# Start-up of the attention phase: issuing queue of the stacked-key DMAs for the first two groups, and where the tensor engine waits for the late fills

A Trainium2 kernel in raw Bass, reviewed for correctness before it was run.

## The reference

~~~python
import numpy as np
import jax
import jax.numpy as jnp
def _softmax(x, axis=-1):
    return jax.nn.softmax(x, axis=axis)
def _gelu(x):
    return jax.nn.gelu(x, approximate=True)
def _silu(x):
    return jax.nn.silu(x)
def _sigmoid(x):
    return jax.nn.sigmoid(x)
def _layernorm(x, axis=-1, eps=1e-05):
    m = jnp.mean(x, axis=axis, keepdims=True)
    v = jnp.var(x, axis=axis, keepdims=True)
    return (x - m) / jnp.sqrt(v + eps)
def _scatter_add(tgt, idx, src, axis=0):
    return tgt.at[idx].add(src)
def _segment_sum(src, seg, n):
    return jax.ops.segment_sum(src, seg, n)
kernel_name = 'mk_pixart_resid_d1_seqx_r4_c5c29e'
def setup_inputs(seed: int=0):
    np.random.seed(seed)
    _w = jnp.asarray
    def _rec_inputs():
        import jax
        import jax.numpy as jnp
        _rk = jax.random.key(seed)
        x = -0.0002928 + 1 * jax.random.normal(jax.random.fold_in(_rk, 1), (8, 256, 512), jnp.float32)
        _lenS = 256 - jax.random.randint(jax.random.fold_in(_rk, 7), (8,), 0, max(1, 256 // 4) + 1, jnp.int32)
        _lenS2 = 256 - jax.random.randint(jax.random.fold_in(_rk, 8), (8,), 0, max(1, 256 // 4) + 1, jnp.int32)
        _ctx_2048P = jax.random.normal(jax.random.fold_in(_rk, 11), (8, 16, 512), jnp.float32)
        _ctx_2048c = jax.random.dirichlet(jax.random.fold_in(_rk, 511), 0.3 * jnp.ones((16,), jnp.float32), (8, 256))
        _ctx_2048t = jnp.einsum('bsk,bkd->bsd', _ctx_2048c, _ctx_2048P)
        _ctx_2048t = _ctx_2048t * jax.lax.rsqrt(jnp.mean(jnp.square(_ctx_2048t)) + 1e-12) * 0.953939
        ctx_2048 = -1.39393e-06 + 0.999914 * (_ctx_2048t + 0.3 * jax.random.normal(jax.random.fold_in(_rk, 611), (8, 256, 512), jnp.float32))
        itok_B_779_1933 = jax.random.randint(jax.random.fold_in(_rk, 12), (8,), 779, 1934, jnp.int32)
        return (x, ctx_2048, itok_B_779_1933)
    x, ctx_2048, itok_B_779_1933 = _rec_inputs()
    def _L0_xcond_setup():
        import jax, jax.numpy as jnp
        import numpy as np
        NUM_HEADS = 8
        HEAD_DIM = 64
        AVG_K_LENGTH = 20
        SCALE = 1.0 / (HEAD_DIM ** 0.5 * float(np.log(AVG_K_LENGTH)))
        key = jax.random.key(seed)
        k1, k2, k3, k4 = jax.random.split(key, 4)
        B, HD, LQ, LK = (4, NUM_HEADS * HEAD_DIM, 512, 512)
        q = jax.random.normal(k1, (B, HD, LQ), dtype=jnp.float32)
        k = jax.random.normal(k2, (B, HD, LK), dtype=jnp.float32)
        v = jax.random.normal(k3, (B, HD, LK), dtype=jnp.float32)
        k_length = jax.random.randint(k4, (B,), 128, LK + 1, dtype=jnp.int32)
        return {'q': q, 'k': k, 'v': v, 'k_length': k_length}
    _L0_xcond_all = _L0_xcond_setup()
    _L0_xcond_in = {k: v for k, v in _L0_xcond_all.items() if k in ()}
    del _L0_xcond_all
    def _L0_ffn_setup():
        import jax, jax.numpy as jnp
        import numpy as np
        from jax import lax
        DIM = 512
        E = 8
        K = 2
        RANK = 32
        CAP_FACTOR = 1.25
        def gelu(x):
            return jax.nn.gelu(x, approximate=False)
        def _moe_forward(x, gate_w, w1, b1, w2, b2, wd, wu, sw1, sb1, sw2, sb2, swd, swu):
            B, S, D = x.shape
            T = B * S
            cap = max(1, int(T * CAP_FACTOR / E))
            xt = x.reshape(T, D)
            logits = xt @ gate_w
            probs_full = jax.nn.softmax(logits, axis=-1)
            top_p, top_i = lax.top_k(probs_full, K)
            out = jnp.zeros_like(xt)
            for k in range(K):
                e = top_i[:, k]
                w = top_p[:, k]
                onehot = jax.nn.one_hot(e, E, dtype=jnp.int32)
                pos_all = jnp.cumsum(onehot, axis=0) - 1
                pos = jnp.take_along_axis(pos_all, e[:, None], axis=1)[:, 0]
                keep = pos < cap
                pos_c = jnp.where(keep, pos, cap)
                buf = jnp.zeros((E, cap, D), x.dtype).at[e, pos_c].set(xt * keep[:, None].astype(x.dtype), mode='drop')
                h = gelu(jnp.einsum('ecd,edf->ecf', buf, w1) + b1[:, None, :])
                y = jnp.einsum('ecf,efd->ecd', h, w2) + b2[:, None, :]
                a = jnp.einsum('ecr,erd->ecd', gelu(jnp.einsum('ecd,edr->ecr', buf, wd)), wu)
                y = y + a
                tok = y[e, jnp.minimum(pos_c, cap - 1)]
                out = out + tok * keep[:, None].astype(x.dtype) * w[:, None]
            sh = gelu(xt @ sw1 + sb1) @ sw2 + sb2
            sh = sh + gelu(xt @ swd) @ swu
            out = out + 0.2 * sh
            return out.reshape(B, S, D)
        key = jax.random.key(seed)
        ks = jax.random.split(key, 16)
        s = 0.02
        d, h = (DIM, 4 * DIM)
        inp = {'x': jax.random.normal(ks[0], (4, 512, d), dtype=jnp.float32), 'gate_w': jax.random.normal(ks[1], (d, E), dtype=jnp.float32) * s, 'w1': jax.random.normal(ks[2], (E, d, h), dtype=jnp.float32) * s, 'b1': jnp.zeros((E, h), dtype=jnp.float32), 'w2': jax.random.normal(ks[3], (E, h, d), dtype=jnp.float32) * s, 'b2': jnp.zeros((E, d), dtype=jnp.float32), 'wd': jax.random.normal(ks[4], (E, d, RANK), dtype=jnp.float32) * s, 'wu': jax.random.normal(ks[5], (E, RANK, d), dtype=jnp.float32) * s, 'sw1': jax.random.normal(ks[6], (d, h), dtype=jnp.float32) * s, 'sb1': jnp.zeros((h,), dtype=jnp.float32), 'sw2': jax.random.normal(ks[7], (h, d), dtype=jnp.float32) * s, 'sb2': jnp.zeros((d,), dtype=jnp.float32), 'swd': jax.random.normal(ks[8], (d, RANK), dtype=jnp.float32) * s, 'swu': jax.random.normal(ks[9], (RANK, d), dtype=jnp.float32) * s}
        return inp
    _L0_ffn_all = _L0_ffn_setup()
    _L0_ffn_in = {k: v for k, v in _L0_ffn_all.items() if k in ('gate_w', 'w1', 'b1', 'w2', 'b2', 'wd', 'wu', 'sw1', 'sb1', 'sw2', 'sb2', 'swd', 'swu')}
    del _L0_ffn_all
    return {'x': x, 'ctx_2048': ctx_2048, 'itok_B_779_1933': itok_B_779_1933, 'L0_ffn_gate_w': _L0_ffn_in['gate_w'], 'L0_ffn_w1': _L0_ffn_in['w1'], 'L0_ffn_b1': _L0_ffn_in['b1'], 'L0_ffn_w2': _L0_ffn_in['w2'], 'L0_ffn_b2': _L0_ffn_in['b2'], 'L0_ffn_wd': _L0_ffn_in['wd'], 'L0_ffn_wu': _L0_ffn_in['wu'], 'L0_ffn_sw1': _L0_ffn_in['sw1'], 'L0_ffn_sb1': _L0_ffn_in['sb1'], 'L0_ffn_sw2': _L0_ffn_in['sw2'], 'L0_ffn_sb2': _L0_ffn_in['sb2'], 'L0_ffn_swd': _L0_ffn_in['swd'], 'L0_ffn_swu': _L0_ffn_in['swu']}
def reference(x, ctx_2048, itok_B_779_1933, L0_ffn_gate_w, L0_ffn_w1, L0_ffn_b1, L0_ffn_w2, L0_ffn_b2, L0_ffn_wd, L0_ffn_wu, L0_ffn_sw1, L0_ffn_sb1, L0_ffn_sw2, L0_ffn_sb2, L0_ffn_swd, L0_ffn_swu):
    import jax
    import jax.numpy as jnp
    def _L0_xcond_ref(q, k, v, k_length):
        import jax, jax.numpy as jnp
        import numpy as np
        NUM_HEADS = 8
        HEAD_DIM = 64
        AVG_K_LENGTH = 20
        SCALE = 1.0 / (HEAD_DIM ** 0.5 * float(np.log(AVG_K_LENGTH)))
        b, hd, lq = q.shape
        lk = k.shape[-1]
        d = hd // NUM_HEADS
        qh = q.reshape(b, NUM_HEADS, d, lq)
        kh = k.reshape(b, NUM_HEADS, d, lk)
        vh = v.reshape(b, NUM_HEADS, d, lk)
        s = SCALE * jnp.log(k_length.astype(jnp.float32))[:, None, None, None]
        attn = jnp.einsum('bhdq,bhdk->bhqk', qh, kh)
        attn = jax.nn.softmax(s * attn, axis=-1)
        out = jnp.einsum('bhqk,bhdk->bhdq', attn, vh)
        return out.reshape(b, hd, lq)
    def _L0_ffn_ref(x, gate_w, w1, b1, w2, b2, wd, wu, sw1, sb1, sw2, sb2, swd, swu):
        import jax, jax.numpy as jnp
        import numpy as np
        from jax import lax
        DIM = 512
        E = 8
        K = 2
        RANK = 32
        CAP_FACTOR = 1.25
        def gelu(x):
            return jax.nn.gelu(x, approximate=False)
        def _moe_forward(x, gate_w, w1, b1, w2, b2, wd, wu, sw1, sb1, sw2, sb2, swd, swu):
            B, S, D = x.shape
            T = B * S
            cap = max(1, int(T * CAP_FACTOR / E))
            xt = x.reshape(T, D)
            logits = xt @ gate_w
            probs_full = jax.nn.softmax(logits, axis=-1)
            top_p, top_i = lax.top_k(probs_full, K)
            out = jnp.zeros_like(xt)
            for k in range(K):
                e = top_i[:, k]
                w = top_p[:, k]
                onehot = jax.nn.one_hot(e, E, dtype=jnp.int32)
                pos_all = jnp.cumsum(onehot, axis=0) - 1
                pos = jnp.take_along_axis(pos_all, e[:, None], axis=1)[:, 0]
                keep = pos < cap
                pos_c = jnp.where(keep, pos, cap)
                buf = jnp.zeros((E, cap, D), x.dtype).at[e, pos_c].set(xt * keep[:, None].astype(x.dtype), mode='drop')
                h = gelu(jnp.einsum('ecd,edf->ecf', buf, w1) + b1[:, None, :])
                y = jnp.einsum('ecf,efd->ecd', h, w2) + b2[:, None, :]
                a = jnp.einsum('ecr,erd->ecd', gelu(jnp.einsum('ecd,edr->ecr', buf, wd)), wu)
                y = y + a
                tok = y[e, jnp.minimum(pos_c, cap - 1)]
                out = out + tok * keep[:, None].astype(x.dtype) * w[:, None]
            sh = gelu(xt @ sw1 + sb1) @ sw2 + sb2
            sh = sh + gelu(xt @ swd) @ swu
            out = out + 0.2 * sh
            return out.reshape(B, S, D)
        return _moe_forward(x, gate_w, w1, b1, w2, b2, wd, wu, sw1, sb1, sw2, sb2, swd, swu)
    x = x + _L0_xcond_ref(_layernorm(x, axis=-1), ctx_2048, ctx_2048, itok_B_779_1933)
    x = x + _L0_ffn_ref(_layernorm(x, axis=-1), L0_ffn_gate_w, L0_ffn_w1, L0_ffn_b1, L0_ffn_w2, L0_ffn_b2, L0_ffn_wd, L0_ffn_wu, L0_ffn_sw1, L0_ffn_sb1, L0_ffn_sw2, L0_ffn_sb2, L0_ffn_swd, L0_ffn_swu)
    return x
_drawn_inputs = setup_inputs
def setup_inputs(seed=0):
    import zlib
    import numpy as np
    out = dict(_drawn_inputs(seed))
    spreads = {'L0_ffn_b1': (0.0, 0.734),
     'L0_ffn_b2': (0.0, 0.387),
     'L0_ffn_sb1': (0.0, 0.8),
     'L0_ffn_sb2': (0.0, 0.545)}
    factors = {'L0_ffn_wd': 8.0, 'L0_ffn_wu': 8.0, 'L0_ffn_swd': 8.0, 'L0_ffn_swu': 8.0}
    for name, (base, spread) in spreads.items():
        noise = np.random.default_rng([zlib.crc32(name.encode()), seed]).standard_normal(out[name].shape)
        drawn = base * np.exp(spread * noise) if base else spread * noise
        out[name] = jnp.asarray(drawn.astype(out[name].dtype))
    for name, factor in factors.items():
        out[name] = (out[name] * factor).astype(out[name].dtype)
    return out
~~~

## The kernel before

This version passed the check below.

Parts that the change does not touch are left out, as marked.

~~~python
from contextlib import ExitStack
import concourse.bass as bass
from concourse import mybir
import numpy as np
F32 = mybir.dt.float32
BF16 = mybir.dt.bfloat16
I32 = mybir.dt.int32
ALU = mybir.AluOpType
ACT = mybir.ActivationFunctionType
X_AXIS = mybir.AxisListType.X
P = 128
B, C, L = 8, 256, 512
T, D = B * C, L
HEADS, HD = 8, 32
GROUPS = T // P
GH = P // HD
QT = L // P
SCALE = 1.0 / (64 ** 0.5 * float(np.log(20)))
EPS = 1e-5
E, TOPK, RANK = 8, 2, 32
F = 4 * D
CAP = int(T * 1.25 / E)
SLOTS = TOPK * CAP
CH = SLOTS // P
KB, FB = D // P, F // P
PASS = 256
GPP = PASS // P
DROPPED = 1 << 14
WIDE = RANK * 3
# ... lines 30 to 34 left out
class Queue:
    def __init__(self):
        self.items, self.passed = [], {}
    def wait(self, *marks):
        for signal, value in marks:
            if self.passed.get(signal, 0) < value:
                self.passed[signal] = value
                self.items.append((None, signal.sem, value, None))
    def do(self, instruction, *args, done=None, **kwargs):
        self.items.append((instruction, args, kwargs, done))
        if done is not None:
            done.value += done.step
            return done.now()
    def issue(self, engine):
        for instruction, a, b, done in self.items:
            if instruction is None:
                engine.wait_ge(a, b)
            else:
                issued = instruction(*a, **b)
                if done is not None:
                    issued.then_inc(done.sem, done.step)
def build(nc, x, ctx_in, itok, gate_w, w1, b1, w2, b2, wd, wu, sw1, sb1, sw2, sb2, swd, swu, out):
    stack = ExitStack()
    with stack:
        def sb(name, shape, dt):
            return stack.enter_context(nc.sbuf_tensor(name, shape, dt))
        def signal(name, step=1):
            return Signal(stack.enter_context(nc.semaphore(name)), step)
# ... lines 63 to 69 left out
        xn_rows = nc.dram_tensor("normed_rows", [T + P, 2 * D], BF16, kind="Internal").ap()
        table = nc.dram_tensor("slot_table", [E * SLOTS, 2], I32, kind="Internal").ap()
# ... lines 72 to 98 left out
        def at(name, shape, dt, size):
# ... lines 100 to 104 left out
            if offset[0] > limit:
                raise ValueError(f"{name} ends at {offset[0]}, {limit} is the limit")
            return t
        xth = [at(f"xth{i}", [P, KB, PASS], BF16, 2) for i in range(2)]
        xtl = [at(f"xtl{i}", [P, KB, PASS], BF16, 2) for i in range(2)]
        gathered_start = offset[0]
        NX, NS = 4, 4
# ... lines 112 to 115 left out
        QS = [at(f"QS{i}", [P, GH, L], BF16, 2) for i in range(NS)]
        KS = [at(f"KS{i}", [P, GH, L], BF16, 2) for i in range(NS)]
        VT = [at(f"VT{i}", [P, 2, QT, P], BF16, 2) for i in range(2)]
        prob = [at(f"prob{i}", [P, L], F32, 4) for i in range(3)]
        shh, shl = (hidden[:, k * FB * PASS:(k + 1) * FB * PASS].rearrange("p (f n) -> p f n", n=PASS) for k in range(2))
        NPH = 8
# ... lines 122 to 126 left out
        MS = at("MS", [P, GH * QT, HD], BF16, 2)
# ... lines 128 to 137 left out
        NST = 3
# ... lines 139 to 144 left out
        PB = stack.enter_context(nc.psum_tensor("banks", [P, 8, 512], F32))
        def bank(i):
            return PB[:, i, :]
        s_const = signal("s_const")
        s_pool = signal("s_pool")
        s_dve = signal("s_dve")
        s_act = signal("s_act")
        def fill(view, value):
            pool.do(gp.memset, view, value, done=s_pool)
            pool.wait(s_pool.now())
        fill(ident[:, :], 0.0)
        pool.do(gp.affine_select, out=ident[:, :], in_=ident[:, :], compare_op=ALU.not_equal, fill=1.0,
                base=0, pattern=[[-1, P]], channel_multiplier=1, done=s_pool)
        pool.wait(s_pool.now())
        pool.do(gp.tensor_copy, identb[:, :], ident[:, :], done=s_const)
        fill(before[:, :], 0.0)
# ... lines 161 to 165 left out
        fill(MS[:, :, :], 0.0)
        constants = s_pool.now()
        for queue in (dve, pe, act):
            queue.wait(s_const.now(), constants)
        def step(*args, **kwargs):
            mark = dve.do(*args, done=s_dve, **kwargs)
# ... lines 172 to 184 left out
        s_khi = signal("s_khi")
        s_stack = [dma_signal(f"s_stack{i}") for i in range(NS)]
        s_vt, s_vtc = signal("s_vt"), signal("s_vtc")
        s_phv = signal("s_phv")
# ... lines 189 to 193 left out
        s_x1st = [dma_signal(f"s_x1st{i}") for i in range(GROUPS)]
        s_x2, s_x2r = signal("s_x2hi"), signal("s_x2lo")
        s_x2st = [dma_signal(f"s_x2st{i}") for i in range(2)]
        s_x2t, s_x2tc = signal("s_x2t"), signal("s_x2tc")
        s_gate, s_logit, s_xt = signal("s_gate"), signal("s_logit"), signal("s_xt")
        x_loaded, c_loaded, split_done, khi_done, stacked, vt_done = {}, {}, {}, {}, {}, {}
        s_released, st_done, mrow_done, out_done, x1_stored, x2_stored = {}, {}, {}, {}, {}, {}
        xt_ready = {}
        bank_free = {i: constants for i in range(8)}
        def layer_norm(src, dst, k, link):
            link(dv.bn_stats, stat[:, k, :], src)
            yield
            link(dv.bn_aggr, mv[:, k, 0:2], stat[:, k, :])
            yield
            m = link(dv.tensor_scalar, mv[:, k, 2:3], mv[:, k, 1:2], EPS, None, ALU.add)
            pool.wait(m)
            m = pool.do(gp.tensor_tensor, mv[:, k, 3:4], mv[:, k, 2:3], half[:, :], ALU.pow, done=s_rstd)
            for _ in range(4):
                yield
            dve.wait(m)
            link(dv.tensor_scalar, dst, src, mv[:, k, 0:1], mv[:, k, 3:4], ALU.subtract, ALU.mult)
            yield
        def load_group(g):
            rows = slice(P * g, P * g + P)
            if g >= NX:
                sp.wait(x2_done[g - NX], x1_stored[g - NX])
            x_loaded[g] = sp.do(nc.sync.dma_start, xin[g % NX][:, :], x_rows[rows, :], done=s_x[g % NX])
            if g >= 2:
                sp.wait(split_done[g - 2], khi_done[g - 2])
            c_loaded[g] = sp.do(nc.sync.dma_start, cin[g % 2][:, :], ctx_rows[rows, :], done=s_c[g % 2])
        def prepare(g):
            s, part = g % NS, split[g % 2]
            if g >= 2:
                dve.wait(stacked[g - 2])
                act.wait(stacked[g - 2])
                act.wait(vt_done[g - 2])
                dve.wait(vt_done[g - 2])
            link = chain()
            dve.wait(x_loaded[g])
            if g:
                dve.wait(split_done[g - 1])
            yield from layer_norm(xin[g % NX][:, :], xn[:, :], 0, link)
            link(dv.tensor_copy, part[:, 0, :], xn[:, :])
            act.wait(c_loaded[g])
            khi_done[g] = act.do(ac.activation, part[:, 2, :], cin[g % 2][:, :], ACT.Copy, done=s_khi)
            yield
            link(dv.tensor_tensor, part[:, 1, :], xn[:, :], part[:, 0, :], ALU.subtract, done=s_split)
            yield
            dve.wait(khi_done[g], c_loaded[g])
            split_done[g] = dve.do(dv.tensor_tensor, part[:, 3, :], cin[g % 2][:, :], part[:, 2, :],
                                   ALU.subtract, done=s_split)
            yield
            if g >= NS:
                sp.wait(st_done[g - NS])
            sp.wait(split_done[g], khi_done[g])
            for dst, parts in ((QS[s], (0, 1, 0)), (KS[s], (2, 2, 3))):
                for k, which in enumerate(parts):
                    for h in range(GH):
                        rows = slice(HD * h, HD * h + HD)
                        sp.do(nc.sync.dma_start, dst[HD * k:HD * k + HD, h, :], part[rows, which, :], done=s_stack[s])
            stacked[g] = s_stack[s].now()
            yield
        def transpose_values(g, b):
            pe.wait(split_done[g], khi_done[g], bank_free[b])
            view = bank(b).bitcast(BF16)
            for k in range(2):
                for t in range(QT):
                    at_ = (k * QT + t) * P
                    pe.do(tr, view[:, at_:at_ + P], split[g % 2][:, 2 + k, t * P:t * P + P], identb[:, :],
                          done=s_vt if (k, t) == (1, QT - 1) else None)
            vt_done[g] = s_vt.now()
            act.wait(vt_done[g])
            if g >= 2:
                act.wait(pv_done[g - 2])
            bank_free[b] = act.do(ac.activation, VT[g % 2][:, :, :, :].rearrange("p a t c -> p (a t c)"), view[:, :],
                                  ACT.Copy, done=s_vtc)
            vtc_done[g] = bank_free[b]
        pv_done, vtc_done = {}, {}
        def score_max(g, i, b):
            h, t = divmod(i, QT)
            s = g % NS
            pe.wait(stacked[g], bank_free[b])
            m = pe.do(mm, bank(b), QS[s][0:96, h, t * P:t * P + P], KS[s][0:96, h, :], start=True, stop=True, done=s_S)
            dve.wait(m)
            bank_free[b] = dve.do(dv.reduce_max, rowmax[g % 2][:, i:i + 1], bank(b), X_AXIS, done=s_max)
        ms_done = {}
        def max_parts(g):
            dve.wait(s_max.now())
            if g:
                dve.wait(mrow_done[g - 1])
            mx = rowmax[g % 2][:, :]
            step(dv.tensor_scalar, MS[:, :, 0], mx, -1.0, None, ALU.mult)
            ms_done[g] = dve.do(dv.scalar_tensor_tensor, MS[:, :, 1], mx, -1.0, MS[:, :, 0], ALU.mult, ALU.subtract, done=s_ms)
        def max_rows(g, b):
            s = g % NS
            pe.wait(ms_done[g], bank_free[b])
            for t in range(QT):
                for h in range(GH):
                    last = (t, h) == (QT - 1, GH - 1)
                    pe.do(mm, bank(b)[HD * h:HD * h + HD, t * P:t * P + P], MS[:, h * QT + t, :], identb[:, :],
                          start=True, stop=True, done=s_mrow if last else None)
            mrow_done[g] = s_mrow.now()
            act.wait(mrow_done[g])
            for h in range(GH):
                act.do(ac.activation, QS[s][96:P, h, :], bank(b)[HD * h:HD * h + HD, :], ACT.Copy, done=s_mrowc)
            bank_free[b] = s_mrowc.now()
            mrowc_done[g] = bank_free[b]
        mrowc_done = {}
        tick = {"st": 0}
        ph_mark, pl_mark, ph_read = {}, {}, {}
        def exponentials(g, i, b):
            t, h = divmod(i, GH)
            s, n = g % NS, tick["st"]
            tick["st"] += 1
            pe.wait(stacked[g], mrowc_done[g], bank_free[b])
            m = pe.do(mm, bank(b), KS[s][:, h, t * P:t * P + P], QS[s][:, h, :], start=True, stop=True, done=s_ST)
            act.wait(m)
            if n >= 3:
                act.wait(ph_mark[n - 3], pl_mark[n - 3])
            m = act.do(ac.activation, prob[n % 3][:, :], bank(b), ACT.Exp, scale=scales[:, g // 2:g // 2 + 1], done=s_exp)
            bank_free[b] = m
            if n >= NPH:
                (dve if n % 2 else act).wait(ph_read[n - NPH])
                pool.wait(ph_read[n - NPH])
            if n % 2:
                dve.wait(m)
                ph_mark[n] = dve.do(dv.tensor_copy, ph[n % NPH], prob[n % 3][:, :], done=s_phv)
            else:
                act.wait(m)
                ph_mark[n] = act.do(ac.activation, ph[n % NPH], prob[n % 3][:, :], ACT.Copy, done=s_ph)
            if n % 4 == 3:
                dve.wait(ph_mark[n])
                pl_mark[n] = dve.do(dv.tensor_tensor, pl[n % NPH], prob[n % 3][:, :], ph[n % NPH], ALU.subtract, done=s_plv)
            else:
                pool.wait(ph_mark[n], m)
                pl_mark[n] = pool.do(gp.tensor_tensor, pl[n % NPH], prob[n % 3][:, :], ph[n % NPH],
                                     ALU.subtract, done=s_pl)
            if i == GH * QT - 1:
                st_done[g] = s_ST.now()
        def weighted_values(g, t, b_out, b_sum):
            n0 = g * GH * QT + t * GH
            v = VT[g % 2]
            pe.wait(vtc_done[g], ph_mark[n0 + GH - 2], ph_mark[n0 + GH - 1])
            if t == 0:
                pe.wait(bank_free[b_out], bank_free[b_sum])
            work = [(b_sum, None, ph), (b_out, 0, ph), (b_out, 1, ph), (b_sum, None, pl), (b_out, 0, pl)]
            opened = set()
            for k, (b, part, src) in enumerate(work):
                if src is pl:
                    pe.wait(pl_mark[n0 + GH - 2], pl_mark[n0 + GH - 1])
                for h in range(GH):
                    cols = slice(HD * h, HD * h + HD)
                    lhsT = ones[:, 0:HD] if part is None else v[:, part, t, cols]
                    last = (k, h) == (len(work) - 1, GH - 1)
                    pe.do(mm, bank(b)[cols, :], lhsT, src[(n0 + h) % NPH],
                          start=t == 0 and b not in opened, stop=t == QT - 1 and k >= 3, done=s_pv if last else None)
                opened.add(b)
                if k == len(work) - 1:
                    for h in range(GH):
                        ph_read[n0 + h] = s_pv.now()
                    if t == QT - 1:
                        pv_done[g] = s_pv.now()
                yield
        def finish_attention(g, b_out, b_sum):
            rows = slice(P * g, P * g + P)
            link = chain()
            dve.wait(pv_done[g])
            if g:
                dve.wait(out_done[g - 1])
            for q in range(QT):
                cols = slice(q * P, q * P + P)
                link(dv.reciprocal, rden[:, cols], bank(b_sum)[:, cols])
                yield
            bank_free[b_sum] = s_dve.now()
            o = xin[g % NX]
            bank_free[b_out] = link(dv.tensor_tensor, rden[:, :], bank(b_out), rden[:, :], ALU.mult)
            yield
            out_done[g] = link(dv.tensor_tensor, o[:, :], o[:, :], rden[:, :], ALU.add, done=s_out)
            sp.wait(out_done[g])
            x1_stored[g] = sp.do(nc.sync.dma_start, out[rows, :], o[:, :], done=s_x1st[g])
            yield
            x2 = x2s[g % 2]
# ... lines 376 to 385 left out
            sp.wait(m)
            x2_stored[g] = sp.do(nc.sync.dma_start, xn_rows[rows, :], r[:, :, :].rearrange("p a d -> p (a d)"), done=s_x2st[g % 2])
            yield
        x2t_done, x2_done = {}, {}
        def transpose_tokens(g, b):
            p, col = g // GPP, (g % GPP) * P
            x2 = x2s[g % 2]
            pe.wait(x2_done[g], bank_free[b])
            for k in range(KB):
                pe.do(tr, bank(b)[:, k * P:k * P + P], x2[:, k * P:k * P + P], ident[:, :], done=s_x2t if k == KB - 1 else None)
# ... lines 396 to 416 left out
            dve.wait(gate_done[g])
            bank_free[b] = dve.do(dv.tensor_copy, logits[:, g, :], bank(b)[:, 0:E], done=s_logit)
        gate_done, pass_up_done = {}, {}
        s_up, s_gelu, s_hh, s_hl = signal("s_up"), signal("s_gelu"), signal("s_hh"), signal("s_hl")
# ... lines 421 to 429 left out
        def rank_features(x_hi, x_lo, halves, units):
# ... lines 431 to 433 left out
            count["up"] += 1
            pe.wait(wd_ready["now"], *[bank_free[b0 + j] for j in range(len(halves))])
            for j, (c0, w) in enumerate(halves):
                k = 0
# ... lines 438 to 448 left out
            for j in range(len(halves)):
                bank_free[b0 + j] = m
            o = low[n % 2]
            dve.wait(m)
            if n >= 2:
                dve.wait(low_read[n - 2])
            step(dv.tensor_copy, o[0:WIDE, 0:total], lowf[:, 0:total])
            low_done[n] = step(dv.tensor_tensor, o[HD:2 * HD, 0:total], lowf[HD:2 * HD, 0:total], o[HD:2 * HD, 0:total], ALU.subtract)
            return n
        def up_block(x_hi, x_lo, halves, fb, units, bias, hh, hl, shared=False):
            n = count["up"]
            count["up"] += 1
            b0 = units[n % len(units)]
            pe.wait(w1_ready["now"][fb // 4], *[bank_free[b0 + j] for j in range(len(halves))])
            f0 = fb * P
            k = 0
# ... lines 465 to 478 left out
            for j in range(len(halves)):
                bank_free[b0 + j] = m
            if shared:
                act.wait(m, last_down[0])
# ... lines 483 to 492 left out
        def down_chunk(c, first_up, rank_n, ybanks, store, hh, hl):
# ... lines 494 to 496 left out
            cols = slice(c * P, c * P + P)
            pe.wait(bank_free[b], low_done[rank_n], *wu_ready["now"])
            pe.do(mm, bank(b), low[rank_n % 2][:, cols], wus[:, :], start=True, stop=False)
            for fb in range(FB):
# ... lines 501 to 508 left out
            if n >= 3:
                act.wait(y_stored[n - 3])
            bank_free[b], y_stored[n] = store(n, b)
        s_stage = [dma_signal(f"s_stage{i}") for i in range(NST)]
        s_wd, s_wu = dma_signal("s_wd"), dma_signal("s_wu")
# ... lines 514 to 517 left out
        def load_weights(stages, src, dst_hi, dst_lo, written_over):
# ... lines 519 to 523 left out
            buf = stages[i].rearrange("p (a w) -> p a w", w=w)
            m = sp.do(nc.sync.dma_start, buf, src, done=s_stage[i])
            def split_them(by_gpsimd=False):
                act.wait(m, *written_over)
# ... lines 528 to 540 left out
        def w2_quarter(stages, w, q, written_over):
            rows = slice(q * 4, q * 4 + 4)
            return load_weights(stages, w.rearrange("(k p) d -> p k d", p=P)[:, rows, :], w2h[:, rows, :], w2l[:, rows, :], written_over)
        def rank_down_weights(w, written_over):
            sp.wait(written_over, *stage_free.get("wd", []))
            m = sp.do(nc.sync.dma_start, wdf[:, :, :], w.rearrange("(k p) r -> p k r", p=P), done=s_wd)
            dve.wait(m, written_over)
            for j in range(3):
# ... lines 549 to 553 left out
        def rank_up_weights(w, bias_row, written_over):
            sp.wait(written_over, *b2_parts_ready, *stage_free.get("wu", []))
            for j in range(3):
                sp.do(nc.sync.dma_start, wuf[j * RANK:(j + 1) * RANK, :], w, done=s_wu)
            wu_loaded = s_wu.now()
            for j in range(3):
                sp.do(nc.sync.dma_start, wus[96 + j:97 + j, :], b2parts[bias_row:bias_row + 1, j, :], done=s_rankb)
            dve.wait(wu_loaded, written_over)
            step(dv.tensor_copy, wus[0:WIDE, :], wuf[:, :])
# ... lines 563 to 566 left out
        def shared_weights():
# ... lines 568 to 571 left out
            for k, quarter in enumerate(quarters):
                quarter[3]["now"].append(loads[k](by_gpsimd=True))
                if k + 2 < len(quarters):
                    f, w, q, _ = quarters[k + 2]
                    loads.append(f(hstage, w, q, [constants]))
                yield
            rank_down_weights(swd, constants)
# ... lines 579 to 581 left out
        def store_shared(p, c):
            def store(n, b):
                y = yout[n % 3]
                m = act.do(ac.activation, y[:, :], bank(b), ACT.Copy, scale=0.2, done=s_y)
                rows = slice((p * GPP + c) * P, (p * GPP + c) * P + P)
                pool.wait(m, x1_stored[p * GPP + c])
                return m, pool.do(gp.dma_start, out[rows, :], y[:, :], accum_op=ALU.add, done=s_yst[n % 3])
            return store
        FFN_BANKS = [6, 7]
# ... lines 591 to 607 left out
        def step_of(streams):
            while streams and next(streams[0], "over") == "over":
                streams.pop(0)
        EARLY = 8
        def without_exponentials(w):
            side = [finish_attention(2 * w - 1, *PV_BANKS[1])] if w >= 1 else []
            for k, g in enumerate((2 * w, 2 * w + 1)):
                tokens = [transpose_tokens(g - 2, 2 if k else 5)] if w >= 1 else []
                if g < GROUPS:
                    transpose_values(g, 5 if k else 4)
                for i in range(EARLY if w and k == 0 and g < GROUPS else 0, GH * QT):
                    if g < GROUPS:
                        score_max(g, i, i % 2)
                    step_of(side)
                    if w < 2 and i % 8 == 3:
                        next(weights, None)
                    if i >= 12 or (k and not side):
                        step_of(tokens)
                    if k == 0 and i == 15 and g + 2 < GROUPS:
                        load_group(g + 2)
                    if k == 1 and g < GROUPS:
                        if i == 0:
                            max_parts(g - 1)
                        if i == 4:
                            max_rows(g - 1, 4)
                    if k and i == 11:
                        for rest in side:
                            for _ in rest:
# ... lines 636 to 645 left out
        def with_exponentials(w):
            for k, g in enumerate((2 * w, 2 * w + 1)):
                if k == 1:
                    side = [finish_attention(g - 1, *PV_BANKS[0])]
                else:
                    side = [prepare(n) for n in (g + 2, g + 3) if n < GROUPS]
                values = []
                for i in range(GH * QT):
                    exponentials(g, i, i % 2)
                    if k == 0 and i == 4:
                        max_rows(g + 1, 3)
                    if i >= 3 * k:
                        for _ in range(2):
                            step_of(side)
                    if k == 1 and i >= GH * QT - EARLY and g + 1 < GROUPS:
                        score_max(g + 1, i - (GH * QT - EARLY), 5 - i % 2)
                    yield
                    if i % GH == 1 and i > GH:
                        values = [weighted_values(g, i // GH - 1, *PV_BANKS[k])]
                    for _ in range((0, 1, 2, 2)[i % GH]):
                        step_of(values)
                for rest in side:
                    for _ in rest:
                        pass
                for _ in weighted_values(g, QT - 1, *PV_BANKS[k]):
                    pass
        def together(main, other, ratio, all_of_other=True):
            owed = 0.0
            for _ in main:
                owed += ratio
                while owed >= 1:
                    owed -= 1
                    next(other, None)
            if all_of_other:
                for _ in other:
                    pass
        PV_BANKS = [(4, 5), (2, 3)]
        weights = shared_weights()
        load_group(0)
        load_group(1)
        s_small = dma_signal("s_small")
        sp.do(nc.sync.dma_start, scale_i[:, :], itok.rearrange("(a b) -> a b", a=1).partition_broadcast(P).rearrange("p a b -> p (a b)"), done=s_small)
        sp.do(nc.sync.dma_start, gate[:, :, :], gate_w.rearrange("(k p) e -> p k e", p=P), done=s_small)
        sp.do(nc.sync.dma_start, b1rows[:, :], b1.rearrange("e (c p) -> (e c) p", p=P), done=s_small)
        sp.do(nc.sync.dma_start, sb1rows[:, :], sb1.rearrange("(c p) -> c p", p=P), done=s_small)
        sp.do(nc.sync.dma_start, b2f[0:E, :], b2, done=s_small)
        sp.do(nc.sync.dma_start, b2f[E:E + 1, :], sb2.rearrange("(a d) -> a d", a=1), done=s_small)
        loaded_small = s_small.now()
        next(weights)
        for g in range(2):
            for _ in prepare(g):
                pass
        s_scale = signal("s_scale")
        pool.wait(s_rstd.now())
        for i in range(NS):
            fill(KS[i][96:P, :, :], 1.0)
        fill(wus[96:P, :], 0.0)
        for i in range(2):
            fill(low[i][96:P, :], 1.0)
        filled_late = s_pool.now()
        dve.wait(loaded_small)
        m = dve.do(dv.tensor_copy, scale_f[:, :], scale_i[:, :], done=s_dve)
        act.wait(m)
        m = act.do(ac.activation, scales[:, :], scale_f[:, :], ACT.Ln, done=s_act)
        dve.wait(m)
        m_scale = dve.do(dv.tensor_scalar, scales[:, :], scales[:, :], SCALE, None, ALU.mult, done=s_scale)
        act.wait(m_scale)
        step(dv.tensor_copy, b2parts[:, 0, :], b2f[:, :])
        step(dv.tensor_tensor, b2f[:, :], b2f[:, :], b2parts[:, 0, :], ALU.subtract)
        step(dv.tensor_copy, b2parts[:, 1, :], b2f[:, :])
        m_b2 = step(dv.tensor_tensor, b2parts[:, 2, :], b2f[:, :], b2parts[:, 1, :], ALU.subtract)
        s_bias = signal("s_bias")
        s_biasc = signal("s_biasc")
        pe.wait(loaded_small, filled_late)
        pe.do(tr, bank(5)[:, 0:P], b1rows[:, :], ident[:, :])
        m = pe.do(tr, bank(5)[:, P:P + FB], sb1rows[:, :], ident[0:FB, 0:FB], done=s_bias)
        dve.wait(m)
        dve.do(dv.tensor_copy, b1cols[:, :], bank(5)[:, 0:P], done=s_biasc)
        m_biascols = dve.do(dv.tensor_copy, sb1cols[:, :], bank(5)[:, P:P + FB], done=s_biasc)
        act.wait(m_biascols)
        dve.wait(filled_late)
        sp.wait(filled_late)
        bank_free[5] = m_biascols
        b2_parts_ready[:] = [m_b2]
        LAST = GROUPS // 2
        nothing = iter(())
        for w in range(LAST):
            p = w - 2
            if p == 0:
                for _ in weights:
                    pass
                act.wait(s_wlog.now(), s_whi.now())
                pool.wait(s_wlog.now(), s_whi.now())
            together(without_exponentials(w), shared_up(p) if p >= 0 else nothing, 17 / 12)
            together(with_exponentials(w), shared_down(p) if p >= 0 else nothing, 1)
        for _ in without_exponentials(LAST):
            pass
        offset[0] = routing_scratch
        probs = at("probs", [P, GROUPS, E], F32, 4)
        key = at("key", [P, GROUPS, E], F32, 4)
        onehot = at("onehot", [P, GROUPS, TOPK, E], F32, 4)
        onehotb = at("onehotb", [P, GROUPS, TOPK * E], BF16, 2)
        earlier = at("earlier", [P, GROUPS, TOPK * E], BF16, 2)
        chosen = at("chosen", [P, GROUPS, TOPK * E], F32, 4)
        rank_of_e = at("rank_of_e", [P, E], F32, 4)
        first_slot = at("first_slot", [P, E], F32, 4)
        red = at("red", [P, GROUPS], F32, 4)
        rsum = at("rsum", [P, GROUPS], F32, 4)
        weight = at("weight", [P, GROUPS, TOPK], F32, 4)
        place = at("place", [P, GROUPS, TOPK], F32, 4)
        place0 = at("place0", [P, GROUPS, TOPK], F32, 4)
        keep = at("keep", [P, GROUPS, TOPK], F32, 4)
        slot_of = at("slot_of", [P, GROUPS, TOPK], I32, 4)
        entry = at("entry", [P, GROUPS, TOPK, 2], I32, 4)
        empty = at("empty", [P, E * CH, 2], I32, 4)
        zrows = at("zrows", [P, 2 * D], BF16, 2)
        attention_over = [s_pv.now(), s_ST.now(), s_x2t.now(), s_logit.now(), s_xt.now(), s_out.now(),
                          s_x2r.now(), s_ph.now(), s_pl.now(), s_mrowc.now(), s_gate.now()]
        attention_over += [s.now() for s in s_x1st + s_x2st + s_stack]
        pool.wait(*attention_over)
        s_iota = signal("s_iota")
        s_fill = dma_signal("s_fill")
        pool.do(gp.iota, rank_of_e[:, :], pattern=[[-1, E]], base=E, channel_multiplier=0,
                allow_small_or_imprecise_dtypes=True, done=s_iota)
        pool.do(gp.iota, first_slot[:, :], pattern=[[SLOTS, E]], base=0, channel_multiplier=0,
                allow_small_or_imprecise_dtypes=True, done=s_iota)
        pool.do(gp.memset, empty[:, :, 1], 0, done=s_iota)
        pool.do(gp.iota, empty[:, :, 0], pattern=[[0, E * CH]], base=T, channel_multiplier=1, done=s_iota)
        for k in range(TOPK):
            pool.do(gp.iota, entry[:, :, k, 0], pattern=[[P, GROUPS]], base=0, channel_multiplier=1, done=s_iota)
        pool.do(gp.memset, zrows[:, :], 0.0, done=s_iota)
        iotas = s_iota.now()
        sp.wait(iotas)
        sp.do(nc.sync.dma_start, table.rearrange("(e p c) two -> p e (c two)", p=P, c=CH),
              empty[:, :, :].rearrange("p (e c) two -> p e (c two)", e=E), done=s_fill)
        sp.do(nc.sync.dma_start, xn_rows[T:T + P, :], zrows[:, :], done=s_fill)
        sp.do(nc.sync.dma_start, out[T:T + P, :], zrows[:, :].bitcast(F32), done=s_fill)
        filled = s_fill.now()
        def wide(ap):
# ... lines 785 to 789 left out
        def route():
# ... lines 791 to 823 left out
            for g in range(1, GROUPS):
                step(dv.tensor_tensor, earlier[:, g, :], earlier[:, g - 1, :], onehotb[:, g - 1, :], ALU.add)
                yield
            pe.wait(s_dve.now(), bank_free[5])
            n_all = GROUPS * TOPK * E
            pe.do(mm, bank(5)[:, 0:n_all], before[:, :], onehotb[:, :, :].rearrange("p g k -> p (g k)"), start=True, stop=False)
# ... lines 830 to 835 left out
            yield
            bank_free[5] = s_dve.now()
            step(dv.tensor_reduce, place[:, :, :].rearrange("p g k -> p (g k)"), ch.rearrange("p (a e) -> p a e", e=E), X_AXIS, ALU.add)
            yield
# ... lines 840 to 855 left out
            yield
            entries_ready.append(m)
        s_scatter = dma_signal("s_scatter")
        def scatter():
# ... lines 860 to 867 left out
        HALVES = [(0, CAP), (CAP, CAP)]
        E_UNITS, E_YBANKS, E_TR = [0, 2], [4, 5], [6, 7]
# ... lines 870 to 881 left out
        SPREAD = 6
        def transpose_slots(e):
# ... lines 884 to 887 left out
            for c in range(CH):
                b = E_TR[c % 2]
                pe.wait(bank_free[b])
                view = bank(b).bitcast(BF16)
                for j in range(2 * KB):
                    pe.do(tr, view[:, j * P:j * P + P], xg[:, c, j * P:j * P + P], identb[:, :], done=s_et if j == 2 * KB - 1 else None)
                m = s_et.now()
                dst = slice(c * P, c * P + P)
                src = view.rearrange("p (a k t) -> p a k t", a=2, k=KB)
                act.wait(m)
                mh = act.do(ac.activation, eth[e % 2][:, :, dst], src[:, 0], ACT.Copy, done=s_etc_h)
                act.wait(mh)
                ml = act.do(ac.activation, etl[e % 2][:, :, dst], src[:, 1], ACT.Copy, done=s_etc_l)
                bank_free[b] = ml
                for _ in range(SPREAD):
                    yield
# ... lines 904 to 916 left out
        stage_free.clear()
        for queue in (pe, act, dve, pool, sp):
            queue.wait(*attention_over)
        stages = [s[:, :] for s in stage]
        order = [(e, f, w[e], q) for e in range(E) for f, w in ((w1_quarter, w1), (w2_quarter, w2)) for q in range(4)]
        LEAD = NST - 1
        pending = []
        def next_quarter(written_over):
            while len(pending) < len(order) and len(pending) <= quarter_at[0] + LEAD:
                _, f, w, q = order[len(pending)]
                pending.append(f(stages, w, q, []))
            quarter_at[0] += 1
            act.wait(written_over)
# ... lines 930 to 932 left out
        def first_weights():
            w1_ready["next"] = []
            for q in range(4):
                for _ in range(6):
                    yield
                w1_ready["next"].append(next_quarter(s_up.now()))
            rank_down_weights(wd[0], s_up.now())
            yield
# ... lines 941 to 947 left out
        sp.wait(s_scatter.now())
        m_slots = sp.do(nc.sync.dma_start, slots[:, :, :, :].rearrange("p e c two -> p e (c two)"),
                        table.rearrange("(e p c) two -> p e (c two)", p=P, c=CH), done=s_table)
        gather(0)
# ... lines 952 to 954 left out
        for e in range(E):
# ... lines 956 to 965 left out
            for fb in range(FB):
                if fb % 4 == 0:
                    w2_ready["now"].append(next_quarter(w2_free))
                up_block(hi, lo, HALVES, fb, E_UNITS, b1cols[:, e * FB + fb:e * FB + fb + 1], hh, hl)
            et_read[e] = s_up.now()
            w1_free = s_up.now()
            w1_ready["next"] = []
            for c in range(CH):
                if c < 4 and e + 1 < E:
                    w1_ready["next"].append(next_quarter(w1_free))
                if c == 2 and e + 1 < E:
                    turning = transpose_slots(e + 1)
                for _ in down_chunk(c, first, r, E_YBANKS, store_expert(e, c), hh, hl):
                    if c >= 2 and e + 1 < E:
                        next(turning, None)
                if c == 1 and e + 1 < E:
                    rank_down_weights(wd[e + 1], w1_free)
            low_read[r] = last_down[0]
        sp.wait(*[s.now() for s in s_yst + s_x1st + s_x2st + [s_fill, s_scatter]])
        block = stack.enter_context(nc.Block())
        @block.sync
        def _(engine):
            sp.issue(engine)
        @block.gpsimd
        def _(engine):
            pool.issue(engine)
        @block.scalar
        def _(engine):
            act.issue(engine)
        @block.vector
        def _(engine):
            dve.issue(engine)
        @block.tensor
        def _(engine):
            pe.issue(engine)
_INPUTS = ["x", "ctx_2048", "itok_B_779_1933", "L0_ffn_gate_w", "L0_ffn_w1", "L0_ffn_b1", "L0_ffn_w2", "L0_ffn_b2",
           "L0_ffn_wd", "L0_ffn_wu", "L0_ffn_sw1", "L0_ffn_sb1", "L0_ffn_sw2", "L0_ffn_sb2", "L0_ffn_swd", "L0_ffn_swu"]
def kernel(**inputs):
# ... lines 1004 to 1007 left out
    for name in _INPUTS:
        a = np.ascontiguousarray(inputs[name])
        arrays[f"in_{name}"] = a
        args.append(nc.dram_tensor(f"in_{name}", a.shape, mybir.dt.from_np(a.dtype), kind="ExternalInput").ap())
    out = nc.dram_tensor("out_rows", (T + P, D), F32, kind="ExternalOutput").ap()
# ... lines 1013 to 1016 left out
~~~

## The change

The change shortens the start of the kernel. For groups 0 and 1 the twelve DMAs that build `KS` are issued from the scalar engine's queue while the sync queue issues the twelve for `QS`, so the issue time is shared between two sequencers. The tensor engine no longer waits for the late constant fills before the bias transposes. It waits in `max_rows`, ahead of the first matmul that reads the filled rows of `KS`.

~~~diff
--- before.py
+++ after.py
@@ -245,13 +245,17 @@
             yield
             if g >= NS:
                 sp.wait(st_done[g - NS])
             sp.wait(split_done[g], khi_done[g])
+            queue, engine = sp, nc.sync
             for dst, parts in ((QS[s], (0, 1, 0)), (KS[s], (2, 2, 3))):
+                if g < 2 and dst is KS[s]:
+                    queue, engine = act, nc.scalar
+                    act.wait(split_done[g], khi_done[g])
                 for k, which in enumerate(parts):
                     for h in range(GH):
                         rows = slice(HD * h, HD * h + HD)
-                        sp.do(nc.sync.dma_start, dst[HD * k:HD * k + HD, h, :], part[rows, which, :], done=s_stack[s])
+                        queue.do(engine.dma_start, dst[HD * k:HD * k + HD, h, :], part[rows, which, :], done=s_stack[s])
             stacked[g] = s_stack[s].now()
             yield
         def transpose_values(g, b):
             pe.wait(split_done[g], khi_done[g], bank_free[b])
@@ -285,9 +289,9 @@
             step(dv.tensor_scalar, MS[:, :, 0], mx, -1.0, None, ALU.mult)
             ms_done[g] = dve.do(dv.scalar_tensor_tensor, MS[:, :, 1], mx, -1.0, MS[:, :, 0], ALU.mult, ALU.subtract, done=s_ms)
         def max_rows(g, b):
             s = g % NS
-            pe.wait(ms_done[g], bank_free[b])
+            pe.wait(ms_done[g], bank_free[b], filled_late[0])
             for t in range(QT):
                 for h in range(GH):
                     last = (t, h) == (QT - 1, GH - 1)
                     pe.do(mm, bank(b)[HD * h:HD * h + HD, t * P:t * P + P], MS[:, h * QT + t, :], identb[:, :],
@@ -297,9 +301,9 @@
             for h in range(GH):
                 act.do(ac.activation, QS[s][96:P, h, :], bank(b)[HD * h:HD * h + HD, :], ACT.Copy, done=s_mrowc)
             bank_free[b] = s_mrowc.now()
             mrowc_done[g] = bank_free[b]
-        mrowc_done = {}
+        mrowc_done, filled_late = {}, []
         tick = {"st": 0}
         ph_mark, pl_mark, ph_read = {}, {}, {}
         def exponentials(g, i, b):
             t, h = divmod(i, GH)
@@ -701,9 +705,9 @@
             fill(KS[i][96:P, :, :], 1.0)
         fill(wus[96:P, :], 0.0)
         for i in range(2):
             fill(low[i][96:P, :], 1.0)
-        filled_late = s_pool.now()
+        filled_late.append(s_pool.now())
         dve.wait(loaded_small)
         m = dve.do(dv.tensor_copy, scale_f[:, :], scale_i[:, :], done=s_dve)
         act.wait(m)
         m = act.do(ac.activation, scales[:, :], scale_f[:, :], ACT.Ln, done=s_act)
@@ -715,17 +719,17 @@
         step(dv.tensor_copy, b2parts[:, 1, :], b2f[:, :])
         m_b2 = step(dv.tensor_tensor, b2parts[:, 2, :], b2f[:, :], b2parts[:, 1, :], ALU.subtract)
         s_bias = signal("s_bias")
         s_biasc = signal("s_biasc")
-        pe.wait(loaded_small, filled_late)
+        pe.wait(loaded_small)
         pe.do(tr, bank(5)[:, 0:P], b1rows[:, :], ident[:, :])
         m = pe.do(tr, bank(5)[:, P:P + FB], sb1rows[:, :], ident[0:FB, 0:FB], done=s_bias)
         dve.wait(m)
         dve.do(dv.tensor_copy, b1cols[:, :], bank(5)[:, 0:P], done=s_biasc)
         m_biascols = dve.do(dv.tensor_copy, sb1cols[:, :], bank(5)[:, P:P + FB], done=s_biasc)
         act.wait(m_biascols)
-        dve.wait(filled_late)
-        sp.wait(filled_late)
+        dve.wait(filled_late[0])
+        sp.wait(filled_late[0])
         bank_free[5] = m_biascols
         b2_parts_ready[:] = [m_b2]
         LAST = GROUPS // 2
         nothing = iter(())
~~~

## The check

The check is the build for the chip, then a run in the instruction-level simulator with its race detector on. The run must end, and the outputs must be finite and agree with the reference within bounds. The ways it can end:

A. it passes
B. a data race: two accesses to the same memory (SBUF, PSUM or DRAM) that nothing orders, a PSUM bank conflict among them
C. a semaphore race: a wait that different increments can meet, or an increment or clear that is not ordered with a wait and can change what the wait sees
D. deadlock or hang: instructions wait on each other for ever, whether the build finds the cycle, the simulator stops, or the run times out
E. NaN or inf turns up in an output or on the way
F. wrong values: finite, but they differ from the reference by more than the check allows
G. a read of memory that was never written or still holds another tile's data, or an access out of bounds
H. the build refuses the kernel: no space, an operand or instruction that the hardware rules do not allow, or a check of the builder such as low-precision accumulation
I. the chip stops the program with an error

## The review, before the run

**Sources of the moved DMAs.** `KS` takes parts 2, 2, 3. Part 2 is written by the scalar engine (`khi_done`) and part 3 by the vector engine (`split_done`). The new `act.wait(split_done[g], khi_done[g])` precedes the DMAs and covers both. It includes the scalar engine's own activation, which program order alone would not make visible to a DMA. `sp` keeps its own wait for the `QS` half.

**Choice of queue.** `dst is KS[s]` compares the same list object, so it is true on the second tuple only. `queue` and `engine` are set afresh on each call, and for g >= 2 everything stays on `sp`.

**Count on `s_stack[s]`.** Each group issues 2 x 3 x 4 = 24 DMAs of 16, so `stacked[0]` and `stacked[1]` are 384 on their own semaphores. `Queue.do` raises the shared `Signal` whichever queue issues. Two queues now increment one semaphore in no fixed order, but nobody waits for a partial count, and 384 needs all 24.

The next increments of `s_stack[0]` belong to group 4.
- They follow `sp.wait(st_done[0])`, which follows the tensor engine's wait for 384.
- They follow `split_done[4]` and `khi_done[4]`, which come after the vector and scalar engines' waits on `stacked[0]` in `prepare(2)`.

No early increment can fill an older wait.

**Reuse.** `split[0]` is rewritten in group 2 after both writers wait for `stacked[0]`, which includes the scalar-queue DMAs. `KS[0]` is rewritten in group 4 after `st_done[0]`. Both are safe.

**Deadlock.** The scalar queue now stops at `split_done[0]`. That needs the vector engine, the pool engine's `pow` and `khi_done[0]`. The scalar activation stands earlier in the same queue. No weight split stands ahead of this `pow` in the pool queue: `next(weights)` has so far queued only loads on `sp`. Group 1 repeats this, and no cycle appears.

**Late fills.** The pool engine fills `KS[i][96:P]`, `wus[96:P]` and `low[i][96:P]`. The tensor engine's readers are these:
- `score_max` reads `KS[s][0:96, ...]` only, so it touches neither filled rows nor unwritten ones.
- `exponentials` reads all 128 rows. It waits for `mrowc_done[g]` and stands after `max_rows` in the in-order tensor queue, where `filled_late[0]` is awaited.
- `down_chunk` reads `low` and `wus`, first at w = 2, long after `max_rows(0, 4)`.

`filled_late` exceeds `constants` on `s_pool`, so `passed` does not drop the first wait. The list is filled before any `max_rows` call is traced, so `[0]` exists.

**Bias transposes.** They read `b1rows`, `sb1rows` and `ident`. The first two are covered by `loaded_small`, and `ident` by the initial wait on `constants`. Bank 5 is fresh, and `bank_free[5] = m_biascols` guards its next user.

**Lost transitive order.** The scalar engine formerly came after the fills through `m_biascols`. The shown scalar code writes no filled rows; its `QS[s][96:P]` copy follows `max_rows`. The vector and sync queues keep explicit waits before they write `low` or `wus`.

**Least trusted place.** The first two `score_max` matmuls can now overlap the pool fill of `KS[0]`, on partitions 0–95 against 96–127. These are disjoint bytes. The earlier version already let stacking DMAs write rows 0–95 beside the same fills and passed, so partition-level separation is accepted. The semaphore shared by two queues is the second such place, closed by the full-count waits.

**Legality and numerics.** The scalar queue may issue plain HWDGE copies (the Trainium skill, "DMA: Bandwidth & Descriptors"). Shapes, dtypes and arithmetic are unchanged.

Chances: A 87%, B 4%, C 4%, D 2%, E 0.5%, F 0.5%, G 1%, H 0.5%, I 0.5%.

Forecast: A

## The result

The version passed the check.

## Which parts matter

Each of these was run through the same check:

- the change without its part at lines 253 to 253 (from `sp.do(nc.sync.dma_start, dst[HD * k:HD * k + HD, h, :], part[rows, whi`) of the kernel before: passed the check
- the change without its part at lines 289 to 289 (from `pe.wait(ms_done[g], bank_free[b])`) of the kernel before: passed the check
- the change without its part at lines 719 to 727 (from `pe.wait(loaded_small, filled_late)`) of the kernel before: was refused by the build ("ValueError: not enough values to unpack (expected 2, got 1) /   line 1017, in kernel: build(nc, *args, out) /   line 723, in build: pe.wait(loaded_small, filled_late)")

## Why

The version passed, so nothing the detector flags was left unordered. Three places carried the risk.

**The `KS` DMAs on the scalar queue.** They read `part[:, 2, :]`, written by the scalar engine, and `part[:, 3, :]`, written by the vector engine. The added `act.wait(split_done[g], khi_done[g])` stands ahead of them and covers both writers. A wait left on `sp` alone would have let the scalar queue start the copy before the vector subtract finished (not run).

With the issuing line put back to `sp.do(nc.sync.dma_start, ...)` and the rest of the change kept, the check passed too. The move is therefore a choice of issuing queue, and both choices are ordered.

**One semaphore, two queues.** Each of groups 0 and 1 raises its own `s_stack[s]` by 24 x 16 = 384: twelve DMAs from `sp` and twelve from `act`. `stacked[g] = s_stack[s].now()` is taken after both loops, so every waiter asks for the full count. Only all 24 completions reach it. Taking the mark after the `QS` half would have asked for 192, which any mixture of increments from the two queues could meet (not run).

The next use of `s_stack[0]`, in group 4, follows `sp.wait(st_done[g - NS])`. It therefore comes after the tensor engine has consumed the first 384.

**The late fills.** The pool engine writes 1.0 into `KS[i][96:P]`, and `exponentials` reads all 128 rows. `score_max` reads `KS[s][0:96, h, :]` only, so the matmuls that may now run beside the fills touch other bytes.

The change adds `filled_late[0]` to the wait in `max_rows`. The run without that addition passed, so something else orders the fills before the reads. It is in the shown code:
- `dve.wait(filled_late[0])` is queued before the main loop.
- `max_parts` queues the vector instruction that gives `ms_done[g]` later in the same queue.
- `max_rows` waits for `ms_done[g]`, so the fills are complete by then.
- `exponentials` of that group follows in the tensor queue and also waits for `mrowc_done[g]`.

The same vector wait covers most of `score_max`. From the third tile of group 0 through group 1, `bank_free[b]` is a `reduce_max` mark behind that wait. Only the first two tiles, on banks 0 and 1, can run ahead of it.

The added wait is thus a second guard. If `dve.wait(filled_late[0])` were removed as well, the path just traced would be gone. Any order left would have to come by a longer way, such as `sp.wait(filled_late[0])`, a weight load issued behind it, and the scalar queue's wait for that load ahead of the copies behind `mrowc_done[0]` (not run).

**The bias transposes.** They read `b1rows`, `sb1rows` and `ident`. `pe.wait(loaded_small)` and the initial wait on `constants` cover these, so the dropped wait was not theirs.

**What is not settled.** The third run was refused with "not enough values to unpack (expected 2, got 1)". The restored line hands the list `filled_late` to `Queue.wait`, which expects pairs. This is a clash of types between old and new lines and says nothing about ordering. No run shows whether the start became faster, and none removes the added `act.wait`. Some writers of `low` and `wus` are in lines left out.

## On a chip

The Trainium skill's page "DMA: Bandwidth & Descriptors" states that copies issued from the scalar and sync queues run on the same 16 DMA engines, so the split saves only issue time. Whether that gain outweighs the time the scalar queue now spends waiting and issuing before its next activations is open, because no timing or chip run is shown.

## The review in hindsight

The forecast was right. Two steps decided it: listing every reader of the filled rows, with `score_max` limited to rows 0–95, and counting 384 on `s_stack` with no waiter on a partial value.

One thing is missing. For `exponentials` the review says it "stands after `max_rows` in the in-order tensor queue, where `filled_late[0]` is awaited", which is right but names the new wait as the one source of the order. The run without that wait passed. The order was already carried by `dve.wait(filled_late[0])` ahead of the vector instruction behind `ms_done[g]`, which `max_rows` waits for.

The review mentions the vector wait only as a guard for writes to `low` or `wus`. Following the vector queue from that wait to `max_parts` would have shown the added wait to be redundant.

## What to carry to other kernels

When a wait is moved or dropped, list every reader of the guarded bytes, then follow the other queues' waits too: a mark from an engine that has already waited carries that order along, as `ms_done` did here. When DMAs that share a semaphore are split over two queues, give the new queue its own waits on the sources and check that each waiter asks for the full count. When a mark becomes a list, check every use of the old name; here the run that restored an old use was refused by the build.
